# A change to a kernel

A Trainium2 kernel in Tile for eight cores. Each change is traced through the code before it is run; then its result is given, and at the end why.

## The inputs

From the reference program:

~~~python
kernel_name = 'mk_hybrid_d1_jaxref_r8_6f90a3'
~~~

The reference program's inputs, by name, type and shape, before any split over the cores:

~~~text
L0_attn_a_x: bfloat16 [4, 1024, 128]
L0_attn_a_w_attn: bfloat16 [256, 128]
L0_attn_a_b_attn: bfloat16 [256]
L0_attn_a_w_k2: bfloat16 [128, 128]
L0_attn_a_b_k2: bfloat16 [128]
L0_attn_a_w_proj: bfloat16 [128, 128]
L0_attn_a_b_proj: bfloat16 [128]
L0_attn_b_W_in: bfloat16 [128, 512]
L0_attn_b_conv_w: bfloat16 [256, 1, 4]
L0_attn_b_conv_b: bfloat16 [256]
L0_attn_b_W_x: bfloat16 [256, 96]
L0_attn_b_W_dt: bfloat16 [64, 256]
L0_attn_b_b_dt: bfloat16 [256]
L0_attn_b_A_log: bfloat16 [256, 16]
L0_attn_b_D: bfloat16 [256]
L0_attn_b_W_out: bfloat16 [256, 128]
L0_ffn_sw1: bfloat16 [128, 256]
L0_ffn_sw2: bfloat16 [128, 256]
L0_ffn_sw3: bfloat16 [256, 128]
L0_ffn_ew1: bfloat16 [8, 128, 256]
L0_ffn_ew2: bfloat16 [8, 128, 256]
L0_ffn_ew3: bfloat16 [8, 256, 128]
L0_ffn_rw: bfloat16 [128, 8]
L0_ffn_rb: bfloat16 [8]
~~~

## The kernel

This version passes the check below. Parts that the changes do not touch are left out, as marked.

~~~python
import contextlib
import numpy as np
from concourse import mybir, bass
from concourse.libnrt import PhysicalAddress
from concourse.kernels.custom_comms.operand import DstId, remote_transfer
from concourse.kernels.custom_comms.subchip_allgather import plan
A = mybir.ActivationFunctionType
O = mybir.AluOpType
BF, HF, F32, U32 = mybir.dt.bfloat16, mybir.dt.float16, mybir.dt.float32, mybir.dt.uint32
T, D = 1024, 128
LS = [256, 512, 256]
NCH = len(LS)
ST = [sum(LS[:c]) for c in range(NCH)]
SC = 8.0 ** -0.5
def input_shard_spec():
    return {
        "L0_attn_a_x": (("core_a", "core_b"), None, None),
        "L0_attn_a_w_k2": ("hbm", None),
        "L0_attn_a_b_k2": ("hbm",),
        "L0_attn_b_W_dt": (None, "hbm"),
        "L0_attn_b_b_dt": ("hbm",),
        "L0_attn_b_A_log": ("hbm", None),
        "L0_attn_b_D": ("hbm",),
    }
class K:
    pass
def kernel(tc, ins, outs):
    nc = tc.nc
    V, S, G, PE = nc.vector, nc.scalar, nc.gpsimd, nc.tensor
    i_ = lambda n: ins["L0_" + n]
    k = K()
    with contextlib.ExitStack() as st:
        P = st.enter_context(tc.sbuf_pool(name="sb", bufs=1))
        PS = st.enter_context(tc.psum_pool(name="ps", bufs=1))
        DR = st.enter_context(tc.tile_pool(name="dr", bufs=1, space=bass.MemoryType.DRAM))
        def sb(name, shape, dt=HF, bufs=1):
            return P.tile(shape, dt, tag=name, name=name, bufs=bufs)
        def pt_(tag, bufs, shape=None, dt=F32):
            return PS.tile(shape or [128, 512], dt, tag=tag, name=tag, bufs=bufs)
        def sc():
            return pt_("sc", 2, [128, 2, 512])
        def pv():
            return pt_("pv", 1)
        def ab(dt=F32):
            return pt_("ab", 2, [128, 512] if dt == F32 else [128, 1024], dt)
        def acc():
            return pt_("acc", 1)
        def exp_table():
            if k.table != "exp":
                S.preload_act_table_set("natural_log_exp_and_others")
                k.table = "exp"
        def silu_table():
            if k.table != "silu":
                S.preload_act_table_set("silu_and_others")
                k.table = "silu"
        k.table = "exp0"
# ... lines 57 to 63 left out
        def send(slot, src_of, dst_of):
            for arm in tc.SwitchCoreId([mybir.EngineType.Pool], n=128):
                me = plan(2, 0)[arm.pa.phys]
                tr = []
                for d, w in enumerate(me.writes):
                    pa = PhysicalAddress.from_phys(w.dst)
                    tr.append(remote_transfer(
                        dst_ids=[DstId(rid=pa.rid, pnc=pa.pnc)], dma_engine_mask=w.engines,
                        remote_sem=cc.sems[slot].sem, src=src_of(d), dst=dst_of(me.rank)))
                cc.remote_dma_fused(tr)
# ... lines 74 to 77 left out
        ra = pida % 2
        S.preload_act_table_set("exp_and_others")
        ii = np.arange(128)
        table = np.zeros((128, 402), np.float32)
        table[:, 0:128] = np.eye(128)
        blk = (ii[:, None] // 32 == ii[None] // 32) & (ii[:, None] % 32 < 8) & (ii[None] % 32 < 8)
        table[:, 128:256] = blk
        table[:, 256:384] = ii[:, None] < ii[None]
        table[:, 384:392] = np.arange(8)[None]
        table[8::32, 392] = 1.0
        table[:, 393] = 1e-5
        table[0:64, 394:402] = ii[:64, None] // 8 == ii[None, :8]
        tabh = np.zeros((128, 128 + 256), np.float16)
        tabh[:, 0:128] = np.eye(128)
        for f in range(64):
            tabh[f, 128 + (f // 32) * 128 + 32 * ((f // 8) % 4) + f % 8] = 1.0
        vs = np.zeros((256, 64), np.float16)
        for c in range(2):
            for f in range(64):
                vs[c * 128 + 64 * c + f, f] = 1.0
        pat = np.zeros((2, 2048), np.float16)
        pat[0, 8::32] = 1.0
        tabd = nc.inline_tensor(table, name="tabd")
        tabhd = nc.inline_tensor(tabh, name="tabhd")
        vsd = nc.inline_tensor(vs, name="vsd")
        patd = nc.inline_tensor(pat, name="patd")
        xt = sb("xt", [128, 8, D], BF)
        xv = i_("attn_a_x")[0, :, :].rearrange("(n p) d -> p n d", p=128)
        nc.sync.dma_start(out=xt[:, 0:2, :], in_=xv[:, 0:2, :])
        th = sb("th", [128, 384])
        nc.scalar.dma_start(out=th[:], in_=tabhd[:, :])
        wnat = sb("wnat", [64, 3, D], BF)
        wa = i_("attn_a_w_attn")
        nc.sync.dma_start(out=wnat[:, 0, :], in_=wa[bass.ds(r * 64, 64), :])
        nc.sync.dma_start(out=wnat[:, 1, :], in_=wa[bass.ds(r * 64 + 128, 64), :])
        nc.scalar.dma_start(out=wnat[:, 2, :], in_=i_("attn_a_w_k2")[:, :])
        bnat = sb("bnat", [64, 3], BF)
        ba = i_("attn_a_b_attn").rearrange("(a b) -> a b", b=1)
        nc.sync.dma_start(out=bnat[:, 0:1], in_=ba[bass.ds(r * 64, 64), :])
        nc.sync.dma_start(out=bnat[:, 1:2], in_=ba[bass.ds(r * 64 + 128, 64), :])
        nc.scalar.dma_start(out=bnat[:, 2:3], in_=i_("attn_a_b_k2").rearrange("(a b) -> a b", b=1)[:, :])
        nc.sync.dma_start(out=xt[:, 2:6, :], in_=xv[:, 2:6, :])
        vsel = sb("vsel", [128, 64])
        nc.scalar.dma_start(out=vsel[:], in_=vsd[bass.ds(ra * 128, 128), :])
        vaug = sb("vaug", [128, 8, 8, 32])
        yar = sb("yar", [128, 8, 8, 32])
        eau = sb("eau", [128, 8, 8, 32])
        nc.scalar.dma_start(out=vaug[:].rearrange("p a b c -> p (a b c)"), in_=patd[0:1, :].to_broadcast([128, 2048]))
        tab = sb("tab", [128, 402], F32)
        nc.sync.dma_start(out=tab[:], in_=tabd[:, :])
        nc.sync.dma_start(out=xt[:, 6:8, :], in_=xv[:, 6:8, :])
        nc.scalar.dma_start(out=yar[:].rearrange("p a b c -> p (a b c)"), in_=patd[1:2, :].to_broadcast([128, 2048]))
        nc.scalar.dma_start(out=eau[:].rearrange("p a b c -> p (a b c)"), in_=patd[1:2, :].to_broadcast([128, 2048]))
        xo = [sb(f"xo{c}", [128, LS[c] // 256, D], BF) for c in range(NCH)]
        for c in range(NCH):
            nc.sync.dma_start(out=xo[c][:], in_=i_("attn_a_x")[0, bass.ds(r * (LS[c] // 2) + ST[c], LS[c] // 2), :].rearrange("(n p) d -> p n d", p=128))
        wpn = sb("wpn", [128, D], BF)
        nc.sync.dma_start(out=wpn[:], in_=i_("attn_a_w_proj")[:, :])
        bpr = sb("bpr", [1, D], BF)
        nc.sync.dma_start(out=bpr[:], in_=i_("attn_a_b_proj").rearrange("(a b) -> a b", a=1)[:, :])
# ... lines 138 to 169 left out
        nc.sync.dma_start(out=winz[:], in_=win[:, bass.ds(r * 128 + 256, 128)])
        nc.sync.dma_start(out=wdt[:], in_=i_("attn_b_W_dt")[:, :])
        nc.sync.dma_start(out=bdt[:], in_=i_("attn_b_b_dt").rearrange("(a b) -> a b", a=1)[:, :])
        nc.sync.dma_start(out=alog[:], in_=i_("attn_b_A_log")[:, :])
        nc.sync.dma_start(out=dcol[:], in_=i_("attn_b_D").rearrange("(a b) -> a b", b=1)[:, :])
        nc.sync.dma_start(out=wo[:], in_=i_("attn_b_W_out")[:, :].rearrange("(a p) d -> p a d", p=128))
        idf = tab[:, 0:128]
        blockm = tab[:, 128:256]
        strict = tab[:, 256:384]
        iota8 = tab[:, 384:392]
        row8 = tab[:, 392:393]
        epsc = tab[:, 393:394]
        headsel = tab[0:64, 394:402]
        idh = th[:, 0:128]
        sel = th[0:64, 128:384]
        idb = sb("idb", [128, 128], BF)
        ones = sb("ones", [1, 512])
        G.memset(ones[:], 1.0)
        nhalf = sb("nhalf", [128, 8], F32)
        G.memset(nhalf[:], -0.5)
        def rstd(mv, ve, n, act):
            if act:
                exp_table()
                S.activation(ve[:, 0:n], mv[:, 0:n, 1], A.Ln, bias=epsc)
                S.activation(ve[:, 0:n], ve[:, 0:n], A.Exp, scale=-0.5)
            else:
                V.tensor_scalar(ve[:, 0:n], mv[:, 0:n, 1], 1e-5, None, op0=O.add)
                G.tensor_tensor(ve[:, 0:n], ve[:, 0:n], nhalf[:, 0:n], op=O.pow)
        def layernorm(xin, n, xout, act=True):
            stt = sb("stt", [128, 8, 6], F32, 3)
            mv = sb("mv", [128, 8, 2], F32, 3)
            ve = sb("ve", [128, 8], F32, 3)
            for t in range(n):
                V.bn_stats(stt[:, t, :], xin[:, t, :])
            for t in range(n):
                V.bn_aggr(mv[:, t, :], stt[:, t, :])
            rstd(mv, ve, n, act)
            for t in range(n):
                V.tensor_scalar(xout[:, t, :], xin[:, t, :], mv[:, t, 0:1], ve[:, t:t + 1], op0=O.subtract, op1=O.mult)
        V.tensor_copy(idb[:], idh)
        wpad = sb("wpad", [128, 3, 256], BF)
        selb = sb("selb", [64, 256], BF)
        V.tensor_copy(selb[:], sel)
        ps = sc()
        for m in range(3):
            PE.matmul(ps[:, m // 2, (m % 2) * 256:(m % 2) * 256 + 256], lhsT=wnat[:, m, :], rhs=selb[:], start=True, stop=True)
        S.copy(wpad[:, 0:2, :].rearrange("p a b -> p (a b)"), ps[:, 0, :])
        S.copy(wpad[:, 2, :], ps[:, 1, 0:256])
        bcol = sb("bcol", [128, 2, 3], F32)
        bt = sb("bt", [128, 2], F32)
        def biases():
            ps = ab()
            for g in range(2):
                PE.matmul(ps[:, 3 * g:3 * g + 3], lhsT=selb[:, g * 128:(g + 1) * 128], rhs=bnat[:], start=(g == 0), stop=(g == 1))
            V.tensor_copy(bcol[:], ps[:, 0:6].rearrange("p (g m) -> p g m", g=2))
            V.tensor_scalar(bcol[:, :, 1], bcol[:, :, 1], row8, None, op0=O.add)
            V.tensor_scalar(bt[:], bcol[:, :, 2], 0.01 * SC, None, op0=O.mult)
        def bound():
            sq = sb("sq", [64, 2, D], F32)
            nr_ = sb("nr_", [64, 2], F32)
            ba_ = sb("ba_", [64, 2], F32)
            pr_ = sb("pr_", [64, 1], F32)
            mb = sb("mb", [1, 2], F32)
            fl = sb("fl", [1, 1], mybir.dt.int32)
            V.tensor_tensor(sq[:], wnat[:, 0:2, :], wnat[:, 0:2, :], op=O.mult)
            V.tensor_reduce(nr_[:], sq[:], axis=mybir.AxisListType.X, op=O.add)
            half = sb("half", [64, 2], F32)
            G.memset(half[:], 0.5)
            G.tensor_tensor(nr_[:], nr_[:], half[:], op=O.pow)
            V.scalar_tensor_tensor(ba_[:], bnat[:, 0:2], -1.0, bnat[:, 0:2], op0=O.mult, op1=O.max)
            V.scalar_tensor_tensor(nr_[:], nr_[:], 11.32, ba_[:], op0=O.mult, op1=O.add)
            V.tensor_tensor(pr_[:], nr_[:, 0:1], nr_[:, 1:2], op=O.mult)
            ps = ab()
            PE.matmul(ps[0:1, 0:8], lhsT=pr_[:], rhs=headsel, start=True, stop=True)
            V.tensor_reduce(mb[:, 0:1], ps[0:1, 0:8], axis=mybir.AxisListType.X, op=O.max)
            V.tensor_scalar(mb[:, 1:2], mb[:, 0:1], 60.0 / SC, None, op0=O.is_gt)
            V.tensor_copy(fl[:], mb[:, 1:2])
            k.flag = nc.values_load(fl[0:1, 0:1], engines=(mybir.EngineType.PE, mybir.EngineType.DVE), min_val=0, max_val=1)
        def true_max(c):
            with tc.If(k.flag > 0):
                nm = sb("nm", [128, 8, 32], HF)
                mrow = sb("mrow", [128, 8], F32)
                V.memset(nm[:], 0.0)
                for t in range(ST[c] // 128, (ST[c] + LS[c]) // 128):
                    ts = slice(t * 128, t * 128 + 128)
                    for h in range(8):
                        g, j = h // 4, h % 4
                        rows = slice(32 * j, 32 * j + 8)
                        ps = sc()
                        pf = ps[:].rearrange("p a b -> p (a b)")
                        for o in range(0, (t + 1) * 128, 512):
                            w = min(512, (t + 1) * 128 - o)
                            PE.matmul(pf[:, o:o + w], lhsT=qT[rows, g, ts], rhs=kT[rows, g, o:o + w], start=True, stop=True, tile_position=(32 * j, 0))
                        V.scalar_tensor_tensor(pf[:, ts], strict, -1e30, pf[:, ts], op0=O.mult, op1=O.add)
                        V.tensor_reduce(mrow[:, h:h + 1], pf[:, 0:(t + 1) * 128], axis=mybir.AxisListType.X, op=O.max)
                    V.tensor_scalar(nm[:, :, 8], mrow[:], -1.0, None, op0=O.mult)
                    pt = ab(HF)
                    for g in range(2):
                        PE.transpose(pt[:, g * 128:(g + 1) * 128], nm[:, 4 * g:4 * g + 4, :].rearrange("p j i -> p (j i)"), idh)
                    V.tensor_tensor(qT[:, :, ts], qT[:, :, ts], pt[:, 0:256].rearrange("p (g t) -> p g t", g=2), op=O.add)
        xn = sb("xn", [128, 8, D])
        xnT = sb("xnT", [128, T + 1])
        qT = sb("qT", [128, 2, T])
        kT = sb("kT", [128, 2, T])
        qaT = sb("qaT", [128, 2, T])
        kaT = sb("kaT", [128, 2, T])
        katok = sb("katok", [128, 8, 256])
        vsh = sb("vsh", [128, 8, 64])
        k.S = None
        def xnorm(lo, hi, act=False):
            n = (hi - lo) // 128
            layernorm(xt[:, lo // 128:hi // 128], n, xn[:, lo // 128:hi // 128], act)
            ps = ab(HF)
            for t in range(n):
                PE.transpose(ps[:, t * 128:(t + 1) * 128], xn[:, lo // 128 + t, :], idh)
            V.tensor_copy(xnT[:, lo:hi], ps[:, 0:hi - lo])
        def qk(lo, hi):
            w = hi - lo
            for g in range(2):
                gs = slice(g * 128, g * 128 + 128)
                p1 = ab()
                PE.matmul(p1[:, 0:w], lhsT=wpad[:, 0, gs], rhs=xnT[:, lo:hi], start=True, stop=True)
                V.tensor_scalar(qT[:, g, lo:hi], p1[:, 0:w], bcol[:, g, 0:1], None, op0=O.add)
                p1 = ab()
                PE.matmul(p1[:, 0:w], lhsT=wpad[:, 1, gs], rhs=xnT[:, lo:hi], start=True, stop=True)
                S.activation(kT[:, g, lo:hi], p1[:, 0:w], A.Identity, bias=bcol[:, g, 1:2])
        def vproj(lo, hi):
            ps = ab()
            a, n = lo // 128, (hi - lo) // 128
            for t in range(n):
                PE.matmul(ps[:, t * 64:(t + 1) * 64], lhsT=xnT[:, lo + t * 128:lo + t * 128 + 128], rhs=vsel[:], start=(t == 0), stop=(t == n - 1))
            V.tensor_copy(vaug[:, a:a + n, :, 0:8], ps[:, 0:n * 64].rearrange("p (t h i) -> p t h i", t=n, h=8))
        def qaka(lo, hi):
            w = hi - lo
            for g in range(2):
                gs = slice(g * 128, g * 128 + 128)
                V.scalar_tensor_tensor(qaT[:, g, lo:hi], qT[:, g, lo:hi], 0.02, qT[:, g, lo:hi], op0=O.mult, op1=O.min)
                p2 = ab()
                PE.matmul(p2[:, 0:w], lhsT=wpad[:, 2, gs], rhs=xnT[:, lo:hi], start=True, stop=True)
                S.activation(kaT[:, g, lo:hi], p2[:, 0:w], A.Tanh, bias=bt[:, g:g + 1], scale=0.01 * SC)
                V.tensor_scalar(kaT[:, g, lo:hi], kaT[:, g, lo:hi], 0.5 * SC, 0.5 * SC, op0=O.mult, op1=O.add)
        def vshift(ts):
            ps = ab()
            for t in ts:
                o = t * 128 + 1
                PE.matmul(ps[:, (t - ts[0]) * 64:(t - ts[0] + 1) * 64], lhsT=xnT[:, o:o + 128], rhs=vsel[:], start=(t == ts[0]), stop=(t == ts[-1]))
            n = len(ts)
            V.tensor_copy(vsh[:, ts[0]:ts[0] + n, :], ps[:, 0:n * 64].rearrange("p (t f) -> p t f", t=n))
        def katoks(lo, hi):
            a, n = lo // 128, (hi - lo) // 128
            for g in range(2):
                ps = ab(HF)
                for t in range(n):
                    PE.transpose(ps[:, t * 128:(t + 1) * 128], kaT[:, g, lo + t * 128:lo + t * 128 + 128], idh)
                V.tensor_copy(katok[:, a:a + n, g * 128:(g + 1) * 128], ps[:, 0:n * 128].rearrange("p (t f) -> p t f", t=n))
        class Attn:
            def __init__(self, c):
                self.c, self.kb0, self.L, self.s0 = c, ST[c] // 128, LS[c], ST[c]
                kb0 = self.kb0
                if LS[c] == 512:
                    packs = [[(kb, 0)] for kb in range(kb0)] + [[(kb0, 0)], [(kb0 + 1, 1), (kb0 + 3, 3)], [(kb0 + 2, 2)]]
                else:
                    packs = [[(kb, 0), (kb + 1, 0)] for kb in range(0, kb0, 2)] + [[(kb0, 0), (kb0 + 1, 1)]]
                self.work = [(g, pk) for g in range(2) for pk in packs]
                self.i = 0
                self.pend = []
                self.y = [None, None]
                self.done = [False, False]
            def score(self):
                c, L, s0 = self.c, self.L, self.s0
                g, pk = self.work[self.i]
                self.i += 1
                off, segs = 0, []
                for kb, dq in pk:
                    segs.append((kb, dq, off, L - 128 * dq))
                    off += L - 128 * dq
                pts = []
                for jp in range(2):
                    s_ = sc()
                    pt = sb("pt", [128, 2, 512], BF, 4)
                    for kb, dq, o, w in segs:
                        for jj in range(2):
                            j = 2 * jp + jj
                            rows = slice(32 * j, 32 * j + 9)
                            PE.matmul(s_[:, jj, o:o + w], lhsT=kT[rows, g, kb * 128:kb * 128 + 128],
                                      rhs=qT[rows, g, s0 + 128 * dq:s0 + L], start=True, stop=True, tile_position=(32 * j, 0))
                    S.activation(pt[:, :, 0:off], s_[:, :, 0:off], A.Exp, scale=SC)
                    for kb, dq, o, w in segs:
                        if kb >= self.kb0:
                            G.affine_select(out=pt[:, :, o:o + 128], in_=pt[:, :, o:o + 128], pattern=[[0, 2], [1, 128]],
                                            compare_op=O.is_ge, fill=0.0, base=0, channel_multiplier=-1)
                    pts.append(pt)
                self.pend.append((g, pts, segs))
            def pvmm(self):
                g, pts, segs = self.pend.pop(0)
                first = self.y[g] is None
                if first:
                    self.y[g] = pv()
                last = self.kb0 + 2 if self.L == 512 else self.kb0 + 1
                for kb, dq, o, w in segs:
                    for j in range(4):
                        PE.matmul(self.y[g][32 * j:32 * j + 32, 128 * dq:self.L], lhsT=vaug[:, kb, 4 * g + j, :], rhs=pts[j // 2][:, j % 2, o:o + w],
                                  start=first, stop=(kb == last), tile_position=(0, 32 * j))
                    first = False
                if segs[-1][0] == last:
                    self.finish(g)
            def step(self, n=1):
                if k.table == "silu":
                    exp_table()
                for _ in range(n):
                    if self.i < len(self.work):
                        self.score()
                        if len(self.pend) > 1:
                            self.pvmm()
                    elif self.pend:
                        self.pvmm()
            def finish(self, g):
# ... lines 387 to 395 left out
                tsl = slice(kb0, kb0 + n)
                V.tensor_tensor(yar[:, tsl, 4 * g:4 * g + 4, 0:8], yt4[:, :, :, 0:8], rec[:, 0:n].unsqueeze(3).to_broadcast([128, n, 4, 8]), op=O.mult)
                V.tensor_tensor(eau[:, tsl, 4 * g:4 * g + 4, 0:8], vsh[:, tsl].rearrange("p t (h i) -> p t h i", h=8)[:, :, 4 * g:4 * g + 4],
                                yar[:, tsl, 4 * g:4 * g + 4, 0:8], op=O.subtract)
        def ma_scores(t0):
            ma = sb("ma", [128, 4, 4, 128], HF, 2)
            for jp in range(2):
                s_ = sc()
                for tt in range(2):
                    ts = slice((t0 + tt) * 128, (t0 + tt) * 128 + 128)
# ... lines 406 to 413 left out
        def ma_out(c, tp, ma, ysend):
            yT = acc()
            LO = LS[c] // 2
# ... lines 417 to 443 left out
        def ma_all(c, mid=None):
            ysend = sb(f"ysend{c}", [128, 2, 2, LS[c] // 2], HF, 1)
            for tp in range(LS[c] // 256):
                ma_out(c, tp, ma_scores(ST[c] // 128 + 2 * tp), ysend)
                if mid:
                    mid()
            send(c, lambda d: ysend[:, d], lambda s: yfull[c][:, s])
        x1, x2, x3 = [[sb(f"x{i}_{c}", [128, LS[c] // 256, D], F32) for c in range(NCH)] for i in (1, 2, 3)]
# ... lines 452 to 455 left out
        def proj(c):
            n = LS[c] // 256
            cc.wait_inc(cc.sems[c], 16, acquire=[yfull[c][:]], expected_ns=2500)
            ps = ab()
            for t in range(n):
                o = ps[:, t * 128:(t + 1) * 128]
                PE.matmul(o, lhsT=ones[:, 0:128], rhs=bprh[:], start=(t == 0), stop=False)
                for s in range(2):
                    for g in range(2):
                        PE.matmul(o, lhsT=yfull[c][:, s, g, t * 128:(t + 1) * 128], rhs=wpp[:, 2 * s + g, :], start=False, stop=(t == n - 1 and s == 1 and g == 1))
            V.tensor_tensor(fl_(x1[c]), ps[:, 0:n * 128], fl_(xo[c]), op=O.add)
        def normT(tiles, name, act):
            n = len(tiles)
            xf = sb("xf", [128, 2, D], HF, 2)
            stt = sb("stt", [128, 8, 6], F32, 3)
            mv = sb("mv", [128, 8, 2], F32, 3)
            ve = sb("ve", [128, 8], F32, 3)
            for t, x_ in enumerate(tiles):
                V.bn_stats(stt[:, t, :], x_)
            for t in range(n):
                V.bn_aggr(mv[:, t, :], stt[:, t, :])
            rstd(mv, ve, n, act)
            for t, x_ in enumerate(tiles):
                V.tensor_scalar(xf[:, t, :], x_, mv[:, t, 0:1], ve[:, t:t + 1], op0=O.subtract, op1=O.mult)
            ps = ab(HF)
            for t in range(n):
                PE.transpose(ps[:, t * 128:(t + 1) * 128], xf[:, t, :], idh)
            xT = sb(name, [128, 256], HF, 2)
            V.tensor_copy(xT[:, 0:n * 128], ps[:, 0:n * 128])
            return xT
        EXP = [8] + list(range(8))
        class FFN:
            def __init__(self, tiles, big=False, act=True):
                self.tiles, self.n, self.N, self.big = tiles, len(tiles), 128 * len(tiles), big
                self.xT = normT([t[0] for t in tiles], "xT", act)
                self.sl = sb("sl", [128, 9, 512], HF, 1)
            def run(self):
                self.a([8])
                self.gates()
                self.a(range(0, 4))
                self.a(range(4, 8))
                self.b()
# ... lines 498 to 522 left out
            def a(self, es):
                silu_table()
                N = self.N
# ... lines 526 to 589 left out
        tl1 = lambda c: [(x1[c][:, t, :], x2[c][:, t, :]) for t in range(LS[c] // 256)]
        tl2 = lambda c: [(x3[c][:, t, :], x4[c][:, t, :]) for t in range(LS[c] // 256)]
        wk = sb("wk", [128, 2, 4, D])
        cbf = sb("cbf", [128, 2], F32)
        na = sb("na", [128, 16], F32)
        dd = sb("dd", [128, 128])
        dcf = sb("dcf", [128, 1], F32)
        k.h = None
        def late_consts():
            wpz = sb("wpz", [128, 4, 4, 32], BF)
            G.memset(wpz[:], 0.0)
            G.tensor_copy(wpz[:, :, :, 0:8], wpn[:].rearrange("p (s j i) -> p s j i", s=4, j=4))
            ps = ab(BF)
            for s in range(4):
                PE.transpose(ps[:, s * 128:(s + 1) * 128], wpz[:, s].rearrange("p j i -> p (j i)"), idb[:])
            V.tensor_copy(wpp[:].rearrange("p s d -> p (s d)"), ps[:, 0:512])
            bpr2 = sb("bpr2", [1, D], F32)
            G.tensor_scalar(bpr2[:], bpr[:], 2.0, None, op0=O.mult)
            G.tensor_copy(bprh[:], bpr2[:])
            G.memset(xm[0][:, 0:4], 0.0)
            S.activation(na[:], alog[:], A.Exp)
            G.tensor_scalar(na[:], na[:], -1.0, None, op0=O.mult)
            for o in range(2):
                for q in range(4):
                    G.tensor_tensor(wk[:, o, q, :], winx[:, o, :], cwb[:, o, :, q], op=O.mult)
            G.tensor_copy(cbf[:], cb[:])
            G.tensor_copy(dcf[:], dcol[:])
            G.tensor_scalar(dd[:], idf, dcf[:, 0:1], None, op0=O.mult)
        def mamba_in(c, act=True):
            LO = LS[c] // 2
            xT = normT([x2[c][:, t, :] for t in range(LO // 128)], "xT2", act)
            send(NCH + c, lambda d: xT[:, 0:LO], lambda s: xm[c][:, 4 + s * LO:4 + (s + 1) * LO])
        class Mamba:
            def __init__(self, c):
                self.c, self.L = c, LS[c]
            def head(self):
                c, L = self.c, self.L
                cc.wait_inc(cc.sems[NCH + c], 16, acquire=[xm[c][:]], expected_ns=2500)
                silu_table()
                xc = self.xc = sb("xc", [128, 2, 512], HF, 2)
# ... lines 630 to 645 left out
                scr = DR.tile([32, L], HF, tag=f"scr{c}", name=f"scr{c}")
# ... lines 647 to 653 left out
            def softplus(self):
                xc, xds, L = self.xc, self.xds, self.L
                dl = ab()
                PE.matmul(dl[:, 0:L], lhsT=bdt[:], rhs=ones[:, 0:L], start=True, stop=False)
                PE.matmul(dl[:, 0:L], lhsT=wdt[:], rhs=xds[0:64, 0:L], start=False, stop=True)
                t1 = sb("t1", [128, 512], F32)
                self.delta = delta = sb("delta", [128, 512], F32, 2)
                exp_table()
                S.activation(t1[:, 0:L], dl[:, 0:L], A.Abs)
                S.activation(t1[:, 0:L], t1[:, 0:L], A.Exp, scale=-1.0)
                S.activation(t1[:, 0:L], t1[:, 0:L], A.Ln, bias=1.0)
                V.scalar_tensor_tensor(delta[:, 0:L], dl[:, 0:L], 0.0, t1[:, 0:L], op0=O.max, op1=O.add)
                self.u = sb("u", [128, 512], HF, 2)
                V.tensor_tensor(self.u[:, 0:L], delta[:, 0:L], xc[:, 0, 0:L], op=O.mult)
                self.hn = sb("hn", [128, 16], HF, 2)
                self.yp, self.hcs = None, []
            def quad(self, q):
                exp_table()
                L, bc = self.L, self.bcs[q]
                dA, bb = [sb(nm, [128, 4, 512], HF, 2) for nm in ("dA", "bb")]
                hc = hs = sb("hs", [128, 4, 512], HF, 4)
                for n in range(4):
                    S.activation(dA[:, n, 0:L], self.delta[:, 0:L], A.Exp, scale=na[:, 4 * q + n:4 * q + n + 1])
                w = 512 // L
                for n in range(0, 4, w):
                    G.tensor_tensor(bb[:, n:n + w, 0:L], bc[:, 0, n:n + w, 0:L], self.u[:, 0:L].unsqueeze(1).to_broadcast([128, w, L]), op=O.mult)
                for n in range(4):
                    V.tensor_tensor_scan(hs[:, n, 0:L], dA[:, n, 0:L], bb[:, n, 0:L], 0.0 if k.h is None else k.h[:, 4 * q + n:4 * q + n + 1], O.mult, O.add)
                V.tensor_copy(self.hn[:, 4 * q:4 * q + 4], hs[:, :, L - 1])
                for n in range(0, 2, w):
                    G.tensor_tensor(hc[:, n:n + w, 0:L], hs[:, n:n + w, 0:L], bc[:, 1, n:n + w, 0:L], op=O.mult)
                V.tensor_tensor(hc[:, 2:4, 0:L], hs[:, 2:4, 0:L], bc[:, 1, 2:4, 0:L], op=O.mult)
                self.hcs.append(hc)
            def ysum(self, q):
                L = self.L
                if self.yp is None:
                    self.yp = acc()
                    PE.matmul(self.yp[:, 0:L], lhsT=dd[:], rhs=self.xc[:, 0, 0:L], start=True, stop=False)
                for n in range(4):
                    PE.matmul(self.yp[:, 0:L], lhsT=idh, rhs=self.hcs[q][:, n, 0:L], start=False, stop=(q == 3 and n == 3))
            def tail(self):
                for q in range(4):
                    self.ysum(q)
                k.h = self.hn
                c, L = self.c, self.L
                ym = sb("ym", [128, 512], HF, 2)
                V.tensor_tensor(ym[:, 0:L], self.yp[:, 0:L], self.zs[:, 0:L], op=O.mult)
                send(2 * NCH + c, lambda d: ym[:, d * (L // 2):(d + 1) * (L // 2)], lambda s: yrec[c][:, s])
        def mamba_out(c):
            n = LS[c] // 256
            cc.wait_inc(cc.sems[2 * NCH + c], 16, acquire=[yrec[c][:]], expected_ns=2500)
            ps = ab()
            for t in range(n):
                for s in range(2):
                    PE.matmul(ps[:, t * 128:(t + 1) * 128], lhsT=yrec[c][:, s, t * 128:(t + 1) * 128], rhs=wo[:, s, :], start=(t == 0 and s == 0), stop=(t == n - 1 and s == 1))
            V.tensor_tensor(fl_(x3[c]), ps[:, 0:n * 128], fl_(x2[c]), op=O.add)
        def bcast(c):
            cc.remote_dma_broadcast_einops(every[c][:], fl_(x4[c]), remote_sem=cc.sems[3 * NCH + c], repeat="R p f -> S p R f")
        def store(c):
            n = LS[c] // 256
            cc.wait_inc(cc.sems[3 * NCH + c], 16, acquire=[every[c][:]], expected_ns=3000)
            ev = every[c][:].rearrange("p (b r) (t d) -> p b r t d", b=4, t=n)
            ov = outs[0][:, ST[c]:ST[c] + LS[c], :].rearrange("b (r t p) d -> p b r t d", r=2, t=n)
            for r_ in range(2):
                for t in range(n):
                    (nc.sync if r_ else nc.scalar).dma_start(out=ov[:, :, r_, t], in_=ev[:, :, r_, t])
        R = [(0, 256), (256, 768), (768, 1024)]
        with tc.manual_schedule(engines={mybir.EngineType.Activation}):
            G.memset(xnT[:, T:T + 1], 0.0)
            xnorm(*R[0])
            biases()
            qk(*R[0])
            vproj(*R[0])
            bound()
            AT = [Attn(c) for c in range(NCH)]
            M = [Mamba(c) for c in range(NCH)]
            true_max(0)
            AT[0].step(1)
            xnorm(*R[1])
            vshift([0, 1])
            qaka(*R[0])
            katoks(*R[0])
            AT[0].step(4)
            qk(*R[1])
            vproj(*R[1])
            late_consts()
            true_max(1)
            AT[1].step(1)
            ma_all(0, lambda: AT[1].step(2))
            qaka(*R[1])
            xnorm(*R[2])
            qk(*R[2])
            vproj(*R[2])
            qaka(*R[2])
            true_max(2)
            with tc.high_priority(offset=300):
                proj(0)
                f = FFN(tl1(0), act=False)
                f.run()
                mamba_in(0, act=False)
            vshift([2, 3, 4, 5, 6, 7])
            katoks(*R[1])
            katoks(*R[2])
            AT[1].step(5)
            with tc.high_priority(offset=300):
                M[0].head()
                M[0].softplus()
            AT[1].step(20)
            M[0].quad(0)
            M[0].quad(1)
            ma_all(1)
            M[0].quad(2)
            M[0].quad(3)
            M[0].tail()
            AT[2].step(2)
            with tc.high_priority(offset=300):
                proj(1)
                f = FFN(tl1(1))
                f.run()
                mamba_in(1)
            AT[2].step(20)
            ma_all(2)
            with tc.high_priority(offset=300):
                M[1].head()
                M[1].softplus()
            M[1].quad(0)
            M[1].quad(1)
            with tc.high_priority(offset=300):
                proj(2)
                mamba_out(0)
                f = FFN(tl1(2) + tl2(0), big=True)
                f.run()
                bcast(0)
                mamba_in(2)
            M[1].quad(2)
            M[1].quad(3)
            M[1].tail()
            M[2].head()
            M[2].softplus()
            store(0)
            M[2].quad(0)
            M[2].quad(1)
            with tc.high_priority(offset=300):
                mamba_out(1)
                f = FFN(tl2(1), big=True)
                f.run()
                bcast(1)
            M[2].quad(2)
            M[2].quad(3)
            M[2].tail()
            store(1)
            mamba_out(2)
            f = FFN(tl2(2), big=True)
            f.run()
            bcast(2)
            store(2)
~~~

## The check

Each version is built for the chip and then run in the instruction-level simulator with its race detector on. The run must end, and the outputs must be finite and agree with the reference within bounds. A version can fail by a data race, a semaphore race, a deadlock, NaN or inf, wrong values, a read of memory that it has not written, or a refusal by the build. The simulator fills memory that was never written with NaN and refuses most reads of bytes that still belong to an earlier tile. Tile gives a tile its slot at its first write; tiles of one tag take their slots in the order in which the code first writes them, while other ready work may be reordered; a deadlock over slots is found when the kernel is built.

## Change 1, to the kernel above

~~~diff
--- before.py
+++ after.py
@@ -78,15 +78,15 @@
         ra = pida % 2
         S.preload_act_table_set("exp_and_others")
         ii = np.arange(128)
-        table = np.zeros((128, 402), np.float32)
+        table = np.zeros((128, 384), np.float32)
+        tsm = np.zeros((128, 18), np.float32)
         table[:, 0:128] = np.eye(128)
         blk = (ii[:, None] // 32 == ii[None] // 32) & (ii[:, None] % 32 < 8) & (ii[None] % 32 < 8)
         table[:, 128:256] = blk
         table[:, 256:384] = ii[:, None] < ii[None]
-        table[:, 384:392] = np.arange(8)[None]
-        table[8::32, 392] = 1.0
-        table[:, 393] = 1e-5
-        table[0:64, 394:402] = ii[:64, None] // 8 == ii[None, :8]
+        tsm[:, 0:8] = np.arange(8)[None]
+        tsm[8::32, 8] = 1.0
+        tsm[0:64, 10:18] = ii[:64, None] // 8 == ii[None, :8]
         tabh = np.zeros((128, 128 + 256), np.float16)
         tabh[:, 0:128] = np.eye(128)
         for f in range(64):
@@ -98,6 +98,7 @@
         pat = np.zeros((2, 2048), np.float16)
         pat[0, 8::32] = 1.0
         tabd = nc.inline_tensor(table, name="tabd")
+        tsmd = nc.inline_tensor(tsm, name="tsmd")
         tabhd = nc.inline_tensor(tabh, name="tabhd")
         vsd = nc.inline_tensor(vs, name="vsd")
         patd = nc.inline_tensor(pat, name="patd")
@@ -107,25 +108,25 @@
         th = sb("th", [128, 384])
         nc.scalar.dma_start(out=th[:], in_=tabhd[:, :])
         wnat = sb("wnat", [64, 3, D], BF)
-        wa = i_("attn_a_w_attn")
-        nc.sync.dma_start(out=wnat[:, 0, :], in_=wa[bass.ds(r * 64, 64), :])
-        nc.sync.dma_start(out=wnat[:, 1, :], in_=wa[bass.ds(r * 64 + 128, 64), :])
+        wa = i_("attn_a_w_attn").rearrange("(m h p) d -> p m h d", m=2, h=2)
         nc.scalar.dma_start(out=wnat[:, 2, :], in_=i_("attn_a_w_k2")[:, :])
+        nc.sync.dma_start(out=wnat[:, 0:2, :].unsqueeze(2), in_=wa[:, :, bass.ds(r, 1), :])
         bnat = sb("bnat", [64, 3], BF)
-        ba = i_("attn_a_b_attn").rearrange("(a b) -> a b", b=1)
-        nc.sync.dma_start(out=bnat[:, 0:1], in_=ba[bass.ds(r * 64, 64), :])
-        nc.sync.dma_start(out=bnat[:, 1:2], in_=ba[bass.ds(r * 64 + 128, 64), :])
+        ba = i_("attn_a_b_attn").rearrange("(m h p) -> p m h", m=2, h=2)
+        nc.sync.dma_start(out=bnat[:, 0:2].unsqueeze(2), in_=ba[:, :, bass.ds(r, 1)])
         nc.scalar.dma_start(out=bnat[:, 2:3], in_=i_("attn_a_b_k2").rearrange("(a b) -> a b", b=1)[:, :])
+        tsmall = sb("tsmall", [128, 18], F32)
+        nc.scalar.dma_start(out=tsmall[:], in_=tsmd[:, :])
         nc.sync.dma_start(out=xt[:, 2:6, :], in_=xv[:, 2:6, :])
         vsel = sb("vsel", [128, 64])
         nc.scalar.dma_start(out=vsel[:], in_=vsd[bass.ds(ra * 128, 128), :])
+        nc.sync.dma_start(out=xt[:, 6:8, :], in_=xv[:, 6:8, :])
         vaug = sb("vaug", [128, 8, 8, 32])
         yar = sb("yar", [128, 8, 8, 32])
         eau = sb("eau", [128, 8, 8, 32])
         nc.scalar.dma_start(out=vaug[:].rearrange("p a b c -> p (a b c)"), in_=patd[0:1, :].to_broadcast([128, 2048]))
-        tab = sb("tab", [128, 402], F32)
+        tab = sb("tab", [128, 384], F32)
         nc.sync.dma_start(out=tab[:], in_=tabd[:, :])
-        nc.sync.dma_start(out=xt[:, 6:8, :], in_=xv[:, 6:8, :])
         nc.scalar.dma_start(out=yar[:].rearrange("p a b c -> p (a b c)"), in_=patd[1:2, :].to_broadcast([128, 2048]))
         nc.scalar.dma_start(out=eau[:].rearrange("p a b c -> p (a b c)"), in_=patd[1:2, :].to_broadcast([128, 2048]))
         xo = [sb(f"xo{c}", [128, LS[c] // 256, D], BF) for c in range(NCH)]
@@ -176,10 +177,9 @@
         idf = tab[:, 0:128]
         blockm = tab[:, 128:256]
         strict = tab[:, 256:384]
-        iota8 = tab[:, 384:392]
-        row8 = tab[:, 392:393]
-        epsc = tab[:, 393:394]
-        headsel = tab[0:64, 394:402]
+        iota8 = tsmall[:, 0:8]
+        row8 = tsmall[:, 8:9]
+        headsel = tsmall[0:64, 10:18]
         idh = th[:, 0:128]
         sel = th[0:64, 128:384]
         idb = sb("idb", [128, 128], BF)
@@ -187,34 +187,18 @@
         G.memset(ones[:], 1.0)
         nhalf = sb("nhalf", [128, 8], F32)
         G.memset(nhalf[:], -0.5)
-        def rstd(mv, ve, n, act):
-            if act:
-                exp_table()
-                S.activation(ve[:, 0:n], mv[:, 0:n, 1], A.Ln, bias=epsc)
-                S.activation(ve[:, 0:n], ve[:, 0:n], A.Exp, scale=-0.5)
-            else:
-                V.tensor_scalar(ve[:, 0:n], mv[:, 0:n, 1], 1e-5, None, op0=O.add)
-                G.tensor_tensor(ve[:, 0:n], ve[:, 0:n], nhalf[:, 0:n], op=O.pow)
-        def layernorm(xin, n, xout, act=True):
-            stt = sb("stt", [128, 8, 6], F32, 3)
-            mv = sb("mv", [128, 8, 2], F32, 3)
-            ve = sb("ve", [128, 8], F32, 3)
-            for t in range(n):
-                V.bn_stats(stt[:, t, :], xin[:, t, :])
-            for t in range(n):
-                V.bn_aggr(mv[:, t, :], stt[:, t, :])
-            rstd(mv, ve, n, act)
-            for t in range(n):
-                V.tensor_scalar(xout[:, t, :], xin[:, t, :], mv[:, t, 0:1], ve[:, t:t + 1], op0=O.subtract, op1=O.mult)
-        V.tensor_copy(idb[:], idh)
+        def rstd(mv, ve, n):
+            V.tensor_scalar(ve[:, 0:n], mv[:, 0:n, 1], 1e-5, None, op0=O.add)
+            G.tensor_tensor(ve[:, 0:n], ve[:, 0:n], nhalf[:, 0:n], op=O.pow)
         wpad = sb("wpad", [128, 3, 256], BF)
         selb = sb("selb", [64, 256], BF)
-        V.tensor_copy(selb[:], sel)
-        ps = sc()
-        for m in range(3):
-            PE.matmul(ps[:, m // 2, (m % 2) * 256:(m % 2) * 256 + 256], lhsT=wnat[:, m, :], rhs=selb[:], start=True, stop=True)
-        S.copy(wpad[:, 0:2, :].rearrange("p a b -> p (a b)"), ps[:, 0, :])
-        S.copy(wpad[:, 2, :], ps[:, 1, 0:256])
+        def weights():
+            V.tensor_copy(selb[:], sel)
+            ps = sc()
+            for m in range(3):
+                PE.matmul(ps[:, m // 2, (m % 2) * 256:(m % 2) * 256 + 256], lhsT=wnat[:, m, :], rhs=selb[:], start=True, stop=True)
+            S.copy(wpad[:, 0:2, :].rearrange("p a b -> p (a b)"), ps[:, 0, :])
+            S.copy(wpad[:, 2, :], ps[:, 1, 0:256])
         bcol = sb("bcol", [128, 2, 3], F32)
         bt = sb("bt", [128, 2], F32)
         def biases():
@@ -224,33 +208,35 @@
             V.tensor_copy(bcol[:], ps[:, 0:6].rearrange("p (g m) -> p g m", g=2))
             V.tensor_scalar(bcol[:, :, 1], bcol[:, :, 1], row8, None, op0=O.add)
             V.tensor_scalar(bt[:], bcol[:, :, 2], 0.01 * SC, None, op0=O.mult)
-        def bound():
-            sq = sb("sq", [64, 2, D], F32)
-            nr_ = sb("nr_", [64, 2], F32)
+        sq = sb("sq", [64, 2, D], F32)
+        nr_ = sb("nr_", [64, 2], F32)
+        half = sb("half", [64, 2], F32)
+        G.memset(half[:], 0.5)
+        def bound1():
+            V.tensor_tensor(sq[:], wnat[:, 0:2, :], wnat[:, 0:2, :], op=O.mult)
+            V.tensor_reduce(nr_[:], sq[:], axis=mybir.AxisListType.X, op=O.add)
+            G.tensor_tensor(nr_[:], nr_[:], half[:], op=O.pow)
+        def bound2():
             ba_ = sb("ba_", [64, 2], F32)
             pr_ = sb("pr_", [64, 1], F32)
-            mb = sb("mb", [1, 2], F32)
+            mb = sb("mb", [1, 1], F32)
             fl = sb("fl", [1, 1], mybir.dt.int32)
-            V.tensor_tensor(sq[:], wnat[:, 0:2, :], wnat[:, 0:2, :], op=O.mult)
-            V.tensor_reduce(nr_[:], sq[:], axis=mybir.AxisListType.X, op=O.add)
-            half = sb("half", [64, 2], F32)
-            G.memset(half[:], 0.5)
-            G.tensor_tensor(nr_[:], nr_[:], half[:], op=O.pow)
             V.scalar_tensor_tensor(ba_[:], bnat[:, 0:2], -1.0, bnat[:, 0:2], op0=O.mult, op1=O.max)
             V.scalar_tensor_tensor(nr_[:], nr_[:], 11.32, ba_[:], op0=O.mult, op1=O.add)
             V.tensor_tensor(pr_[:], nr_[:, 0:1], nr_[:, 1:2], op=O.mult)
             ps = ab()
             PE.matmul(ps[0:1, 0:8], lhsT=pr_[:], rhs=headsel, start=True, stop=True)
-            V.tensor_reduce(mb[:, 0:1], ps[0:1, 0:8], axis=mybir.AxisListType.X, op=O.max)
-            V.tensor_scalar(mb[:, 1:2], mb[:, 0:1], 60.0 / SC, None, op0=O.is_gt)
-            V.tensor_copy(fl[:], mb[:, 1:2])
-            k.flag = nc.values_load(fl[0:1, 0:1], engines=(mybir.EngineType.PE, mybir.EngineType.DVE), min_val=0, max_val=1)
-        def true_max(c):
+            V.tensor_reduce(mb[:], ps[0:1, 0:8], axis=mybir.AxisListType.X, op=O.max)
+            V.tensor_scalar(fl[:], mb[:], 60.0 / SC, None, op0=O.is_gt)
+            k.fl = fl
+        def flag():
+            k.flag = nc.values_load(k.fl[0:1, 0:1], engines=(mybir.EngineType.PE, mybir.EngineType.DVE), min_val=0, max_val=1)
+        def true_max(cs):
             with tc.If(k.flag > 0):
                 nm = sb("nm", [128, 8, 32], HF)
                 mrow = sb("mrow", [128, 8], F32)
                 V.memset(nm[:], 0.0)
-                for t in range(ST[c] // 128, (ST[c] + LS[c]) // 128):
+                for t in range(ST[cs[0]] // 128, (ST[cs[-1]] + LS[cs[-1]]) // 128):
                     ts = slice(t * 128, t * 128 + 128)
                     for h in range(8):
                         g, j = h // 4, h % 4
@@ -276,12 +262,23 @@
         katok = sb("katok", [128, 8, 256])
         vsh = sb("vsh", [128, 8, 64])
         k.S = None
-        def xnorm(lo, hi, act=False):
-            n = (hi - lo) // 128
-            layernorm(xt[:, lo // 128:hi // 128], n, xn[:, lo // 128:hi // 128], act)
+        xst = sb("xst", [128, 8, 6], F32)
+        xmv = sb("xmv", [128, 8, 2], F32)
+        xve = sb("xve", [128, 8], F32)
+        def xstats(lo, hi):
+            a, b = lo // 128, hi // 128
+            for t in range(a, b):
+                V.bn_stats(xst[:, t, :], xt[:, t, :])
+            for t in range(a, b):
+                V.bn_aggr(xmv[:, t, :], xst[:, t, :])
+            rstd(xmv[:, a:b], xve[:, a:b], b - a)
+        def xapply(lo, hi):
+            a, n = lo // 128, (hi - lo) // 128
             ps = ab(HF)
+            for t in range(a, a + n):
+                V.tensor_scalar(xn[:, t, :], xt[:, t, :], xmv[:, t, 0:1], xve[:, t:t + 1], op0=O.subtract, op1=O.mult)
             for t in range(n):
-                PE.transpose(ps[:, t * 128:(t + 1) * 128], xn[:, lo // 128 + t, :], idh)
+                PE.transpose(ps[:, t * 128:(t + 1) * 128], xn[:, a + t, :], idh)
             V.tensor_copy(xnT[:, lo:hi], ps[:, 0:hi - lo])
         def qk(lo, hi):
             w = hi - lo
@@ -398,7 +395,7 @@
                 V.tensor_tensor(eau[:, tsl, 4 * g:4 * g + 4, 0:8], vsh[:, tsl].rearrange("p t (h i) -> p t h i", h=8)[:, :, 4 * g:4 * g + 4],
                                 yar[:, tsl, 4 * g:4 * g + 4, 0:8], op=O.subtract)
         def ma_scores(t0):
-            ma = sb("ma", [128, 4, 4, 128], HF, 2)
+            ma = sb("w4", [128, 4, 512], HF, 4)[:].rearrange("p j (a q) -> p j a q", q=128)
             for jp in range(2):
                 s_ = sc()
                 for tt in range(2):
@@ -464,7 +461,7 @@
                     for g in range(2):
                         PE.matmul(o, lhsT=yfull[c][:, s, g, t * 128:(t + 1) * 128], rhs=wpp[:, 2 * s + g, :], start=False, stop=(t == n - 1 and s == 1 and g == 1))
             V.tensor_tensor(fl_(x1[c]), ps[:, 0:n * 128], fl_(xo[c]), op=O.add)
-        def normT(tiles, name, act):
+        def normT(tiles, name):
             n = len(tiles)
             xf = sb("xf", [128, 2, D], HF, 2)
             stt = sb("stt", [128, 8, 6], F32, 3)
@@ -474,7 +471,7 @@
                 V.bn_stats(stt[:, t, :], x_)
             for t in range(n):
                 V.bn_aggr(mv[:, t, :], stt[:, t, :])
-            rstd(mv, ve, n, act)
+            rstd(mv, ve, n)
             for t, x_ in enumerate(tiles):
                 V.tensor_scalar(xf[:, t, :], x_, mv[:, t, 0:1], ve[:, t:t + 1], op0=O.subtract, op1=O.mult)
             ps = ab(HF)
@@ -485,9 +482,9 @@
             return xT
         EXP = [8] + list(range(8))
         class FFN:
-            def __init__(self, tiles, big=False, act=True):
+            def __init__(self, tiles, big=False):
                 self.tiles, self.n, self.N, self.big = tiles, len(tiles), 128 * len(tiles), big
-                self.xT = normT([t[0] for t in tiles], "xT", act)
+                self.xT = normT([t[0] for t in tiles], "xT")
                 self.sl = sb("sl", [128, 9, 512], HF, 1)
             def run(self):
                 self.a([8])
@@ -596,6 +593,7 @@
         dcf = sb("dcf", [128, 1], F32)
         k.h = None
         def late_consts():
+            V.tensor_copy(idb[:], idh)
             wpz = sb("wpz", [128, 4, 4, 32], BF)
             G.memset(wpz[:], 0.0)
             G.tensor_copy(wpz[:, :, :, 0:8], wpn[:].rearrange("p (s j i) -> p s j i", s=4, j=4))
@@ -615,9 +613,9 @@
             G.tensor_copy(cbf[:], cb[:])
             G.tensor_copy(dcf[:], dcol[:])
             G.tensor_scalar(dd[:], idf, dcf[:, 0:1], None, op0=O.mult)
-        def mamba_in(c, act=True):
+        def mamba_in(c):
             LO = LS[c] // 2
-            xT = normT([x2[c][:, t, :] for t in range(LO // 128)], "xT2", act)
+            xT = normT([x2[c][:, t, :] for t in range(LO // 128)], "xT2")
             send(NCH + c, lambda d: xT[:, 0:LO], lambda s: xm[c][:, 4 + s * LO:4 + (s + 1) * LO])
         class Mamba:
             def __init__(self, c):
@@ -666,14 +664,22 @@
                 self.u = sb("u", [128, 512], HF, 2)
                 V.tensor_tensor(self.u[:, 0:L], delta[:, 0:L], xc[:, 0, 0:L], op=O.mult)
                 self.hn = sb("hn", [128, 16], HF, 2)
-                self.yp, self.hcs = None, []
+                self.yp, self.hcs, self.dAs = None, [], []
+            def decay(self, qs=range(4)):
+                exp_table()
+                L = self.L
+                per = 512 // L
+                for q in qs:
+                    if q % per == 0:
+                        w4 = sb("w4", [128, 4, 512], HF, 4)[:].rearrange("p a b -> p (a b)")[:, 0:4 * per * L].rearrange("p (a b) -> p a b", b=L)
+                    dA = w4[:, q % per * 4:q % per * 4 + 4]
+                    for n in range(4):
+                        S.activation(dA[:, n, 0:L], self.delta[:, 0:L], A.Exp, scale=na[:, 4 * q + n:4 * q + n + 1])
+                    self.dAs.append(dA)
             def quad(self, q):
-                exp_table()
                 L, bc = self.L, self.bcs[q]
-                dA, bb = [sb(nm, [128, 4, 512], HF, 2) for nm in ("dA", "bb")]
+                dA, bb = self.dAs[q], sb("bb", [128, 4, 512], HF, 2)
                 hc = hs = sb("hs", [128, 4, 512], HF, 4)
-                for n in range(4):
-                    S.activation(dA[:, n, 0:L], self.delta[:, 0:L], A.Exp, scale=na[:, 4 * q + n:4 * q + n + 1])
                 w = 512 // L
                 for n in range(0, 4, w):
                     G.tensor_tensor(bb[:, n:n + w, 0:L], bc[:, 0, n:n + w, 0:L], self.u[:, 0:L].unsqueeze(1).to_broadcast([128, w, L]), op=O.mult)
@@ -718,89 +724,101 @@
                 for t in range(n):
                     (nc.sync if r_ else nc.scalar).dma_start(out=ov[:, :, r_, t], in_=ev[:, :, r_, t])
         R = [(0, 256), (256, 768), (768, 1024)]
-        with tc.manual_schedule(engines={mybir.EngineType.Activation}):
-            G.memset(xnT[:, T:T + 1], 0.0)
-            xnorm(*R[0])
-            biases()
-            qk(*R[0])
-            vproj(*R[0])
-            bound()
-            AT = [Attn(c) for c in range(NCH)]
-            M = [Mamba(c) for c in range(NCH)]
-            true_max(0)
-            AT[0].step(1)
-            xnorm(*R[1])
-            vshift([0, 1])
-            qaka(*R[0])
-            katoks(*R[0])
-            AT[0].step(4)
-            qk(*R[1])
+        ET = mybir.EngineType
+        with tc.manual_schedule(engines={ET.Activation}):
+            with tc.manual_schedule(engines={ET.DVE, ET.PE, ET.Pool}):
+                G.memset(xnT[:, T:T + 1], 0.0)
+                xstats(*R[0])
+                weights()
+                xapply(*R[0])
+                bound1()
+                biases()
+                bound2()
+                qk(*R[0])
+                flag()
+                xstats(256, 1024)
+                AT = [Attn(c) for c in range(NCH)]
+                M = [Mamba(c) for c in range(NCH)]
+                true_max([0])
+                AT[0].score()
+                xapply(*R[1])
+                vproj(*R[0])
+                AT[0].score()
+                vshift([0, 1])
+                qaka(*R[0])
+                xapply(*R[2])
+                AT[0].pvmm()
+                katoks(*R[0])
+                AT[0].pvmm()
+                qk(*R[1])
+                qk(*R[2])
+                true_max([1, 2])
+            AT[1].step(1)
             vproj(*R[1])
+            ma_all(0, lambda: AT[1].step(2))
+            with tc.high_priority(offset=300):
+                proj(0)
+                f = FFN(tl1(0))
+            vproj(*R[2])
             late_consts()
-            true_max(1)
-            AT[1].step(1)
-            ma_all(0, lambda: AT[1].step(2))
+            AT[1].step(2)
             qaka(*R[1])
-            xnorm(*R[2])
-            qk(*R[2])
-            vproj(*R[2])
             qaka(*R[2])
-            true_max(2)
-            with tc.high_priority(offset=300):
-                proj(0)
-                f = FFN(tl1(0), act=False)
+            with tc.high_priority(offset=300):
                 f.run()
-                mamba_in(0, act=False)
             vshift([2, 3, 4, 5, 6, 7])
             katoks(*R[1])
             katoks(*R[2])
-            AT[1].step(5)
+            AT[1].step(2)
+            with tc.high_priority(offset=300):
+                mamba_in(0)
+            AT[1].step(20)
             with tc.high_priority(offset=300):
                 M[0].head()
                 M[0].softplus()
-            AT[1].step(20)
+            M[0].decay()
             M[0].quad(0)
             M[0].quad(1)
             ma_all(1)
+            AT[2].step(2)
             M[0].quad(2)
             M[0].quad(3)
-            M[0].tail()
-            AT[2].step(2)
             with tc.high_priority(offset=300):
                 proj(1)
                 f = FFN(tl1(1))
                 f.run()
+            M[0].tail()
+            with tc.high_priority(offset=300):
                 mamba_in(1)
             AT[2].step(20)
             ma_all(2)
             with tc.high_priority(offset=300):
                 M[1].head()
                 M[1].softplus()
-            M[1].quad(0)
-            M[1].quad(1)
+            M[1].decay()
+            for q in range(4):
+                M[1].quad(q)
             with tc.high_priority(offset=300):
                 proj(2)
                 mamba_out(0)
                 f = FFN(tl1(2) + tl2(0), big=True)
                 f.run()
-                bcast(0)
                 mamba_in(2)
-            M[1].quad(2)
-            M[1].quad(3)
             M[1].tail()
-            M[2].head()
-            M[2].softplus()
+            bcast(0)
+            with tc.high_priority(offset=300):
+                M[2].head()
+                M[2].softplus()
+            M[2].decay()
             store(0)
-            M[2].quad(0)
-            M[2].quad(1)
+            for q in range(4):
+                M[2].quad(q)
             with tc.high_priority(offset=300):
                 mamba_out(1)
                 f = FFN(tl2(1), big=True)
                 f.run()
-                bcast(1)
-            M[2].quad(2)
-            M[2].quad(3)
             M[2].tail()
+            bcast(1)
             store(1)
             mamba_out(2)
             f = FFN(tl2(2), big=True)
~~~

### Trace

1. The hunks in order.
- Constants: `tab` shrinks to 384 columns. A new `tsm`/`tsmall` of 18 columns holds iota8, row8 and headsel; epsc goes.
- Loads: `wnat[:, 0:2]` and `bnat[:, 0:2]` each become one DMA through a rearranged view. The `xt` loads move.
- `rstd` keeps only the pow form, and `layernorm` goes. `idb` is now written in `late_consts`, and `weights()` wraps the wpad matmuls.
- `bound` splits into `bound1`, `bound2` and `flag`. `true_max` takes a list of chunks.
- `xnorm` splits into `xstats` and `xapply`, with tiles `xst`, `xmv`, `xve`.
- `ma` and `dA` share tag `w4` (4 slots of [128, 4, 512] HF). `decay` takes the Exp work out of `quad`.
- The main program is reordered, and an inner manual schedule for DVE, PE and Pool is added.

2. Constants. `row8 = tsmall[:, 8:9]` matches `tsm[8::32, 8] = 1.0`, and `headsel = tsmall[0:64, 10:18]` matches `tsm[0:64, 10:18]`. `iota8` is columns 0 to 7. Column 9 stays zero and has no printed reader. The only printed users of `epsc` are in the removed branch of `rstd`. These agree.

3. Weight load. `"(m h p) d -> p m h d"` with m=2, h=2 gives row 128m + 64h + p. At h = r this is r·64 for m=0 and r·64+128 for m=1, the two old starts. Source [64, 2, 1, 128] meets destination `wnat[:, 0:2, :].unsqueeze(2)`, also [64, 2, 1, 128]. The bias view gives [64, 2, 1] on both sides. The partition is dim 0 on the SBUF side, as the Trainium skill's SBUF page requires. Correct.

4. Statistics. `xstats(0,256)` writes tiles 0–1 and `xstats(256,1024)` tiles 2–7 of `xst`, `xmv`, `xve`. `xapply(*R[1])` reads tiles 2–5 and `xapply(*R[2])` tiles 6–7, all after `xstats`. `rstd` runs on Pool with SBUF operands only: `G.tensor_tensor(ve[:, 0:n], ve[:, 0:n], nhalf[:, 0:n], op=O.pow)`, with n=6 inside 8 columns of `nhalf`. No unwritten byte here.

5. Bound. `bound1` writes `nr_`, and `bound2` reads it together with `bnat` and `headsel`. `V.tensor_scalar(fl[:], mb[:], 60.0 / SC, None, op0=O.is_gt)` writes an int32 0 or 1 into SBUF. `flag()` runs before `true_max([0])`, so `k.flag` exists. `true_max([1, 2])` covers t = 2..7 after `qk(*R[1])` and `qk(*R[2])`; its largest score row is 1024 fp32, which is the two banks of one `sc` tile. Sound.

6. First chunk's attention. For L=256 and kb0=0 there is one pack `[(0,0),(1,1)]` per g, so the work has two entries. Two `score()` calls fill `pend`, and two `pvmm()` calls empty it. `vproj(*R[0])` precedes both `pvmm` calls. `vshift([0, 1])` reads columns 1..256 of `xnT`; column 256 comes from `xapply(*R[1])`, which is issued earlier. `finish` reads `vsh` tiles 0–1, already written. Some lines of `finish` are left out. In the inner fixed order each `ab` or `sc` tile is read by its evacuating copy before a third tile of its tag is opened, so no circular wait appears in the printed lines.

7. Second chunk's attention. kb0=2 and L=512 give packs [0], [1], [2], [3,5], [4] per g, ten entries in all. `AT[1].step(1)` scores one. The step(2) inside `ma_all(0)` (one trip, 256//256) reaches three scores and two pvmm. The next step(2) reaches five scores and four pvmm. The fifth pvmm, which calls `finish(0)` and reads `vsh` tiles 2–5, comes only in the step(2) after `vshift([2, 3, 4, 5, 6, 7])`. `vaug` tiles 2–5 come from `vproj(*R[1])`, before the first pvmm. Does any score need `late_consts`? No; it reads `kT` and `qT` only.

8. Tag `w4`. First writes in code order: ma of chunk 0 (slot 0), M[0].decay (slots 1 and 2; per=2, 4·2·256 = 2048 elements), two ma of chunk 1 (the first in slot 3), ma of chunk 2, M[1].decay four, M[2].decay two. Slot 0's second use waits for chunk 0's ma. Slot 1's second use waits for M[0] quads 0 and 1, and slot 2's second use waits for M[0] quads 2 and 3. All those readers come earlier in the code. Each M[1] slot is free by its quad before M[2] needs it. Closed by `dA, bb = self.dAs[q], sb("bb", ...)`. Lines of `ma_scores` and `ma_out` are left out.

9. Activation tables. `qaka` uses Tanh while `k.table` is still "exp0", since `FFN(tl1(0))` no longer touches a table and `f.run()` comes after both later `qaka` calls. The set "exp_and_others" holds exp and tanh by the Trainium skill's ScalarE page. `decay` calls `exp_table()`.

10. Moved calls: who writes what `proj(0)` reads? It has `PE.matmul(o, lhsT=ones[:, 0:128], rhs=bprh[:], ...)` and `rhs=wpp[:, 2 * s + g, :]`. The printed writers are `G.tensor_copy(bprh[:], bpr2[:])` and `V.tensor_copy(wpp[:].rearrange("p s d -> p (s d)"), ps[:, 0:512])`, both inside `late_consts`. Before the change, `late_consts()` stood ahead of `ma_all(0, ...)` and of `proj(0)`.

11. The new order is `AT[1].step(1)`, `vproj(*R[1])`, `ma_all(0, lambda: AT[1].step(2))`, then `proj(0)` and `f = FFN(tl1(0))`, then `vproj(*R[2])`, and only then `late_consts()`. Could scheduling put the writer first? Dependencies follow the order of the trace: the read in `proj(0)` is recorded with no earlier writer, and the later copies become writes that wait behind that read. High priority on `proj(0)` pushes the same way. So the first matmul of `proj(0)` meets `bprh` unwritten, and the next ones meet `wpp` unwritten.

12. Could lines 138–169 write these tiles? They are left out. The loads shown bring in `wpn` and `bpr`, the raw forms, and `late_consts` rewrites the whole of `wpp` (512 columns) and `bprh`. The printed lines give no earlier value, and an earlier complete value would make those writes pointless.

13. Remaining places. `xm[0][:, 0:4]`, `na`, `wk`, `dd` come from `late_consts`, and their readers (`M[0].head`, `decay`, `tail`) all come after it. `idb` is written at the top of `late_consts` before its transposes there. M[0].tail opens `acc` and drains it at once, so it holds nothing across FFN work. `bcast(0)` after `M[1].tail()` still precedes `store(0)`.

14. Weighing. Steps 2 to 9 leave no fault; step 11 does, and it holds on every schedule, since program order itself puts the reads first. The simulator would meet never-written `bprh` in `proj(0)`. If it did not stop there, NaN would flow through `x1[0]` into the output; a builder that rejects an unwritten tile would be a refusal instead. The forecast is a read of memory never written.

Verdict before the run: it reads memory that it has not written, or goes out of bounds (chance of passing: 4 in 100).

### Result

The version read memory that it had not written, or went out of bounds.

~~~text
concourse.bass_interp.WorkerFailure: Worker process crashed during simulation: 1 (exit code 1), 2 (exit code 1), 3 (exit code 1), 4 (exit code 1), 5 (exit code 1), 6 (exit code 1), 7 (exit code 1), 8 (exit code 1)
Worker 1 raised RuntimeError: Attempt to read data for sbuf tensor bprh_231 (id: 82) accessed memory that's uninitialized
(The other workers' errors are in this exception's `raised`, and on stderr.)
~~~

## Trying a fix

Steps 10 and 11 found this fault. Worker 1's message names `bprh_231` (id: 82), the `bprh` that `proj(0)` reads; all eight workers crashed. Running `late_consts()` before `ma_all(0, ...)`, as before the change, supplies both `bprh` and `wpp`.

~~~diff
--- before.py
+++ after.py
@@ -756,4 +756,5 @@
             AT[1].step(1)
             vproj(*R[1])
+            late_consts()
             ma_all(0, lambda: AT[1].step(2))
             with tc.high_priority(offset=300):
@@ -761,5 +762,4 @@
                 f = FFN(tl1(0))
             vproj(*R[2])
-            late_consts()
             AT[1].step(2)
             qaka(*R[1])
~~~

Every write of `wpp` and `bprh` now precedes `proj(0)` in program order, so its matmuls wait for them. `late_consts` opens one `ab` tile and drains it at once, adds no space, and its Exp of `alog` still runs under an exp table. The remaining risk is a second fault behind the early crash, in left-out lines or in the shared `w4` slots, whose printed counts hold. A pass is likely. Chance of passing: 88 in 100.

The patched version passed the check.

The run confirms that `late_consts()` ahead of `ma_all(0, ...)` closes the fault; the patched version was not run on a chip. It is a cure: the writes of `wpp` and `bprh` now come before their readers. It gives up the change's later place for all of `late_consts`, so `na`, `wk` and `dd`, which `proj(0)` does not read, are also prepared earlier than needed.

## Why change 1 failed

Tile takes dependencies from the order in which the code accesses a tile. A read placed ahead of the tile's writer has nothing to wait for, and the later write waits behind that read. The rule comes from the language's dependency tracking. Before the change, the place of `late_consts()` ahead of `ma_all(0, ...)` and `proj(0)` protected these lines.

On a chip (not run) the matmuls would take whatever bytes SBUF held there, so the projection would be wrong.

The trace in hindsight. The forecast was right, and for the right cause. Steps 10 and 11 decided it. The result settles the doubt of step 12 for `bprh`: no left-out line had filled it. For `wpp` the message shows nothing.

The following three details are false, and none touches the verdict. Step 1 says that the `xt` loads move; of the three, only the load of `xt[:, 6:8, :]` does. Step 9 says that `FFN(tl1(0))` "no longer touches a table"; the earlier `FFN(tl1(0), act=False)` took the pow branch of `rstd` too, so its constructor did not touch one before either. Step 4 says that `rstd` runs on Pool; only its `G.tensor_tensor` does, and its first line, `V.tensor_scalar(ve[:, 0:n], mv[:, 0:n, 1], 1e-5, None, op0=O.add)`, runs on VectorE.

Steps 6, 8 and 12 rested partly on left-out lines. The patched version's pass bears out the forecast that the early read was the fault and shows no second one behind it.

To carry over. When a change moves a call that writes tiles which other code reads, list every tile it writes and find each one's first reader in the new code order; under Tile a reader placed ahead of its writer gets no wait for that writer.
